# Scheduling of the expert-weight staging and hi/lo split between the Scalar and Vector engines in the attention pipeline

A Trainium2 kernel in raw Bass, reviewed for correctness before it was run.

## The reference

~~~python
import numpy as np
import jax
import jax.numpy as jnp
def _softmax(x, axis=-1):
    return jax.nn.softmax(x, axis=axis)
def _gelu(x):
    return jax.nn.gelu(x, approximate=True)
def _silu(x):
    return jax.nn.silu(x)
def _sigmoid(x):
    return jax.nn.sigmoid(x)
def _layernorm(x, axis=-1, eps=1e-05):
    m = jnp.mean(x, axis=axis, keepdims=True)
    v = jnp.var(x, axis=axis, keepdims=True)
    return (x - m) / jnp.sqrt(v + eps)
def _scatter_add(tgt, idx, src, axis=0):
    return tgt.at[idx].add(src)
def _segment_sum(src, seg, n):
    return jax.ops.segment_sum(src, seg, n)
kernel_name = 'mk_vit_tower_d1_tok_img768_r4_0978e2'
def setup_inputs(seed: int=0):
    np.random.seed(seed)
    _w = jnp.asarray
    def _rec_inputs():
        import jax
        import jax.numpy as jnp
        _rk = jax.random.key(seed)
        x = -0.000356955 + 1 * jax.random.normal(jax.random.fold_in(_rk, 1), (64, 3, 224, 224), jnp.float32)
        return x
    x = _rec_inputs()
    def _L0_tok_setup():
        import jax, jax.numpy as jnp
        import numpy as np
        C, H, W_IMG = (3, 224, 224)
        NP = 14
        PS = H // NP
        D_IN = C * PS * PS
        D = 192
        SEQ = NP * NP + 1
        B = 128
        def _sinusoidal_pos_embed(seq_len, d):
            i = np.arange(seq_len, dtype=np.float64)[:, None]
            j = np.arange(d, dtype=np.float64)[None, :]
            angle = i / np.power(10000.0, (j - j % 2) / d)
            pe = np.where(j % 2 == 0, np.sin(angle), np.cos(angle))
            return jnp.asarray(pe, dtype=jnp.float32)
        key = jax.random.key(seed)
        kx, kw, kc = jax.random.split(key, 3)
        x = jax.random.normal(kx, (B, C, H, W_IMG), dtype=jnp.float32)
        W = jax.random.normal(kw, (D, D_IN), dtype=jnp.float32) * 0.02
        b = jnp.zeros((D,), dtype=jnp.float32)
        class_token = jax.random.uniform(kc, (1, D), dtype=jnp.float32)
        pos_embed = _sinusoidal_pos_embed(SEQ, D)
        return {'x': x, 'W': W, 'b': b, 'class_token': class_token, 'pos_embed': pos_embed}
    _L0_tok_all = _L0_tok_setup()
    _L0_tok_in = {k: v for k, v in _L0_tok_all.items() if k in ('W', 'b', 'class_token', 'pos_embed')}
    del _L0_tok_all
    def _L0_attn_setup():
        import jax, jax.numpy as jnp
        import numpy as np
        HALF_WIN = 6
        def _local_attn(x, w_qkv, w_proj, b_proj, num_heads=12):
            B, N, C = x.shape
            H = num_heads
            D = C // H
            W = 2 * HALF_WIN + 1
            qkv = (x @ w_qkv).reshape(B, N, 3, H, D)
            q, k, v = (qkv[:, :, 0], qkv[:, :, 1], qkv[:, :, 2])
            offs = jnp.arange(-HALF_WIN, HALF_WIN + 1)
            idx = jnp.arange(N)[:, None] + offs[None, :]
            valid = (idx >= 0) & (idx < N)
            idxc = jnp.clip(idx, 0, N - 1)
            k_win = k[:, idxc]
            v_win = v[:, idxc]
            scale = D ** (-0.5)
            scores = jnp.einsum('bnhd,bnwhd->bnhw', q, k_win) * scale
            neg = jnp.asarray(jnp.finfo(scores.dtype).min, scores.dtype)
            scores = jnp.where(valid[None, :, None, :], scores, neg)
            p = jax.nn.softmax(scores, axis=-1)
            out = jnp.einsum('bnhw,bnwhd->bnhd', p, v_win)
            out = out.reshape(B, N, C)
            return out @ w_proj + b_proj
        key = jax.random.key(seed)
        k1, k2, k3 = jax.random.split(key, 3)
        B, N, C = (2, 1024, 192)
        x = jax.random.normal(k1, (B, N, C), dtype=jnp.float32)
        s = 1.0 / np.sqrt(C)
        w_qkv = jax.random.uniform(k2, (C, 3 * C), jnp.float32, -s, s)
        w_proj = jax.random.uniform(k3, (C, C), jnp.float32, -s, s)
        b_proj = jnp.zeros((C,), jnp.float32)
        return {'x': x, 'w_qkv': w_qkv, 'w_proj': w_proj, 'b_proj': b_proj}
    _L0_attn_all = _L0_attn_setup()
    _L0_attn_in = {k: v for k, v in _L0_attn_all.items() if k in ('w_qkv', 'w_proj', 'b_proj')}
    del _L0_attn_all
    def _L0_ffn_setup():
        import jax, jax.numpy as jnp
        import numpy as np
        E, C, F, K = (8, 192, 768, 2)
        key = jax.random.key(seed)
        k0, k1, k2, k3 = jax.random.split(key, 4)
        B, T = (8, 512)
        return {'x': jax.random.normal(k0, (B, T, C), jnp.float32), 'router_w': jax.random.normal(k1, (E, C), jnp.float32) * 0.02, 'w1': jax.random.normal(k2, (E, C, F), jnp.float32) * 0.02, 'b1': jnp.zeros((E, F), jnp.float32), 'w2': jax.random.normal(k3, (E, F, C), jnp.float32) * 0.02, 'b2': jnp.zeros((E, C), jnp.float32)}
    _L0_ffn_all = _L0_ffn_setup()
    _L0_ffn_in = {k: v for k, v in _L0_ffn_all.items() if k in ('router_w', 'w1', 'b1', 'w2', 'b2')}
    del _L0_ffn_all
    return {'x': x, 'L0_tok_W': _L0_tok_in['W'], 'L0_tok_b': _L0_tok_in['b'], 'L0_tok_class_token': _L0_tok_in['class_token'], 'L0_tok_pos_embed': _L0_tok_in['pos_embed'], 'L0_attn_w_qkv': _L0_attn_in['w_qkv'], 'L0_attn_w_proj': _L0_attn_in['w_proj'], 'L0_attn_b_proj': _L0_attn_in['b_proj'], 'L0_ffn_router_w': _L0_ffn_in['router_w'], 'L0_ffn_w1': _L0_ffn_in['w1'], 'L0_ffn_b1': _L0_ffn_in['b1'], 'L0_ffn_w2': _L0_ffn_in['w2'], 'L0_ffn_b2': _L0_ffn_in['b2']}
def reference(x, L0_tok_W, L0_tok_b, L0_tok_class_token, L0_tok_pos_embed, L0_attn_w_qkv, L0_attn_w_proj, L0_attn_b_proj, L0_ffn_router_w, L0_ffn_w1, L0_ffn_b1, L0_ffn_w2, L0_ffn_b2):
    import jax
    import jax.numpy as jnp
    def _L0_tok_ref(x, W, b, class_token, pos_embed):
        import jax, jax.numpy as jnp
        import numpy as np
        C, H, W_IMG = (3, 224, 224)
        NP = 14
        PS = H // NP
        D_IN = C * PS * PS
        D = 192
        SEQ = NP * NP + 1
        B = 128
        def _sinusoidal_pos_embed(seq_len, d):
            i = np.arange(seq_len, dtype=np.float64)[:, None]
            j = np.arange(d, dtype=np.float64)[None, :]
            angle = i / np.power(10000.0, (j - j % 2) / d)
            pe = np.where(j % 2 == 0, np.sin(angle), np.cos(angle))
            return jnp.asarray(pe, dtype=jnp.float32)
        n = x.shape[0]
        p = x.reshape(n, C, NP, PS, NP, PS)
        p = p.transpose(0, 2, 4, 1, 3, 5).reshape(n, NP * NP, D_IN)
        tokens = jnp.einsum('npd,hd->nph', p, W) + b
        cls = jnp.broadcast_to(class_token[None], (n, 1, D))
        tokens = jnp.concatenate([cls, tokens], axis=1)
        return tokens + pos_embed[None]
    def _L0_attn_ref(x, w_qkv, w_proj, b_proj):
        import jax, jax.numpy as jnp
        import numpy as np
        HALF_WIN = 6
        def _local_attn(x, w_qkv, w_proj, b_proj, num_heads=12):
            B, N, C = x.shape
            H = num_heads
            D = C // H
            W = 2 * HALF_WIN + 1
            qkv = (x @ w_qkv).reshape(B, N, 3, H, D)
            q, k, v = (qkv[:, :, 0], qkv[:, :, 1], qkv[:, :, 2])
            offs = jnp.arange(-HALF_WIN, HALF_WIN + 1)
            idx = jnp.arange(N)[:, None] + offs[None, :]
            valid = (idx >= 0) & (idx < N)
            idxc = jnp.clip(idx, 0, N - 1)
            k_win = k[:, idxc]
            v_win = v[:, idxc]
            scale = D ** (-0.5)
            scores = jnp.einsum('bnhd,bnwhd->bnhw', q, k_win) * scale
            neg = jnp.asarray(jnp.finfo(scores.dtype).min, scores.dtype)
            scores = jnp.where(valid[None, :, None, :], scores, neg)
            p = jax.nn.softmax(scores, axis=-1)
            out = jnp.einsum('bnhw,bnwhd->bnhd', p, v_win)
            out = out.reshape(B, N, C)
            return out @ w_proj + b_proj
        return _local_attn(x, w_qkv, w_proj, b_proj)
    def _L0_ffn_ref(x, router_w, w1, b1, w2, b2):
        import jax, jax.numpy as jnp
        import numpy as np
        E, C, F, K = (8, 192, 768, 2)
        B, T, Cc = x.shape
        flat = x.reshape(-1, Cc)
        logits = flat @ router_w.T
        probs = jax.nn.softmax(logits.astype(jnp.float32), axis=-1)
        top_w, top_i = jax.lax.top_k(probs, K)
        top_w = (top_w / top_w.sum(-1, keepdims=True)).astype(x.dtype)
        out = jnp.zeros_like(flat)
        for e in range(E):
            w_e = jnp.sum(top_w * (top_i == e), axis=-1)[:, None]
            h = jax.nn.gelu(flat @ w1[e] + b1[e], approximate=False)
            out = out + w_e * (h @ w2[e] + b2[e])
        return out.reshape(B, T, Cc)
    h = _L0_tok_ref(x, L0_tok_W, L0_tok_b, L0_tok_class_token, L0_tok_pos_embed)
    h = h + _L0_attn_ref(_layernorm(h, axis=-1), L0_attn_w_qkv, L0_attn_w_proj, L0_attn_b_proj)
    h = h + _L0_ffn_ref(_layernorm(h, axis=-1), L0_ffn_router_w, L0_ffn_w1, L0_ffn_b1, L0_ffn_w2, L0_ffn_b2)
    return h
_drawn_inputs = setup_inputs
def setup_inputs(seed=0):
    import zlib
    import numpy as np
    out = dict(_drawn_inputs(seed))
    spreads = {'L0_tok_b': (0.0, 0.1),
     'L0_attn_b_proj': (0.0, 0.1),
     'L0_ffn_b1': (0.0, 0.358),
     'L0_ffn_b2': (0.0, 0.1)}
    factors = {}
    for name, (base, spread) in spreads.items():
        noise = np.random.default_rng([zlib.crc32(name.encode()), seed]).standard_normal(out[name].shape)
        drawn = base * np.exp(spread * noise) if base else spread * noise
        out[name] = jnp.asarray(drawn.astype(out[name].dtype))
    for name, factor in factors.items():
        out[name] = (out[name] * factor).astype(out[name].dtype)
    return out
~~~

## The kernel before

This version deadlocked:

~~~text
DeadlockException: Deadlock detected!
simulate(): machine quiescent with 14 timeline(s) still parked — deadlock:
  core 0 I-10102: parked on SemWait { wait: SyncWait { sync_type: semaphore, id: 135, ant_name: Some("o_lo_set"), wait_mode: sem_ge_imm, wait_value: Some(2), wait_reg: None }, receive_overhead_ns: 12 }
  core 0 I-1428: parked on SemWait { wait: SyncWait { sync_type: semaphore, id: 141, ant_name: Some("aggr2"), wait_mode: sem_ge_imm, wait_value: Some(1), wait_reg: None }, receive_overhead_ns: 35 }
  core 0 I-1430: parked on DeviceAcquire { device: Engine { engine: Pool, component: WAIT_STAGE }, role: OTHER, parts: DeviceParts { mask: 65535, mode: 0 } }
  core 0 I-1432: parked on DeviceAcquire { device: Engine { engine: Pool, component: WAIT_STAGE }, role: OTHER, parts: DeviceParts { mask: 65535, mode: 0 } }
  core 0 I-156: parked on SemWait { wait: SyncWait { sync_type: semaphore, id: 121, ant_name: Some("qk_lo_set"), wait_mode: sem_ge_imm, wait_value: Some(5), wait_reg: None }, receive_overhead_ns: 0 }
  core 0 I-3135: parked on SemWait { wait: SyncWait { sync_type: semaphore, id: 139, ant_name: Some("h2_set"), wait_mode: sem_ge_imm, wait_value: Some(1), wait_reg: None }, receive_overhead_ns: 4 }
  core 0 I-5479: parked on SemWait { wait: SyncWait { sync_type: semaphore, id: 161, ant_name: Some("split_hi"), wait_mode: sem_ge_imm, wait_value: Some(2), wait_reg: None }, receive_overhead_ns: 7 }
[cut]
~~~

Parts that the change does not touch are left out, as marked.

~~~python
from contextlib import ExitStack
import numpy as np
import concourse.bass as bass
from concourse import mybir
F32 = mybir.dt.float32
F16 = mybir.dt.float16
BF16 = mybir.dt.bfloat16
U16 = mybir.dt.uint16
U32 = mybir.dt.uint32
I32 = mybir.dt.int32
ALU = mybir.AluOpType
ACT = mybir.ActivationFunctionType
AX = mybir.AxisListType
IMGS, CHANS, SIDE, NPATCH = 64, 3, 224, 14
PATCH = SIDE // NPATCH
SEQ = NPATCH * NPATCH + 1
D = 192
DIN = CHANS * PATCH * PATCH
KIN = DIN // 128
HEADS, DH = 12, 16
REACH = 6
TOKENS = IMGS * SEQ
WINDOWS, QUERIES, KEYS = 8, 30, 42
TRIO, QUADS = 3, 4
VKEYS, VCOLS = TRIO * KEYS, HEADS * (DH + 1)
SPAN = WINDOWS * QUERIES
ROWS = SPAN // 2
BLOCKS = -(-TOKENS // SPAN)
GROUPS = -(-BLOCKS // 2)
KEY_WIDTH = SPAN + 2 * REACH
H_RING, QK_RING, RING = 6, 3, 4
TAB_PARTS, TAB_ROWS = 110, 440
assert QUERIES + 2 * REACH == KEYS and TRIO * QUADS == HEADS and TAB_ROWS >= SEQ - 1 + SPAN
EXPERTS, FF = 8, 768
MF = FF // 128
WS = 64.0
EPS = 1e-5
MASKED = -1e30
CHOSEN = 2
NUMBER_AT = 2 * D
WEIGHT_AT = NUMBER_AT + 2
PAYLOAD = WEIGHT_AT + 2 * EXPERTS
BATCH = 384
PARTS = BATCH // 128
REGION = TOKENS + BATCH
SPARE = EXPERTS * REGION
BATCHES = (CHOSEN * TOKENS + EXPERTS * (BATCH - 1)) // BATCH
HEAD = (BATCHES - 2) % 4
HEAD += 4 * (HEAD < 3)
THIRD_UP, THIRD_SHIFT = 171, 9
assert PARTS == 3 and all(n * THIRD_UP >> THIRD_SHIFT == n // 3 for n in range((TOKENS + BATCH) // 128 + 1))
STEPS, COUNTS_READ = 26, 13
PART_AT = (0, 5, 11, COUNTS_READ, STEPS)
STACK = [list(range(128)), list(range(128, 192)) + list(range(64)), list(range(64, 192))]
PRODUCTS = [(0, 0, 0), (1, 1, 0), (2, 2, 0), (0, 0, 1), (1, 1, 1)]
def need(eng, sem, value):
    if not isinstance(value, int) or value > 0:
        eng.wait_ge(sem, value)
def need_apart(eng, sem, value, met):
    eng.wait_ge(*met)
    eng.wait_ge(sem, value)
def pipeline(eng, body):
    for t in range(BLOCKS + 9):
        body(t)
def runs(t, behind):
    return behind <= t < BLOCKS + behind
def tile_rows(block, n):
    return max(0, min(ROWS, TOKENS - SPAN * block - ROWS * n))
def groups(t, behind):
    return (t - behind) // 2, (t - behind) % 2 == 0 and runs(t, behind)
PIECES = 3
PIECE_AT = [*range(4, 8), *range(9, BLOCKS, 2)][:PIECES * EXPERTS]
assert len(PIECE_AT) == PIECES * EXPERTS
def expert_piece(t):
    n = PIECE_AT.index(t) if t in PIECE_AT else None
    return (None, None) if n is None else divmod(n, PIECES)
def vit_tower(nc, xt, w_embed, bias_tab, pos, w_qk, w_v, w_p, b_p, router, w1, b1, w2, b2,
              ident, band, above, numbers, token_no, fill, region_at, out):
    sorted_dram = nc.dram_tensor("sorted_scratch", (SPARE + BATCH, PAYLOAD), U16).ap()
    with ExitStack() as ctx:
        def sb(name, shape, dt):
            return ctx.enter_context(nc.sbuf_tensor(name, shape, dt))
        ident16 = sb("ident16", [128, 128], F16)
        w1s = [sb("w1_hi", [128, EXPERTS, 3, FF], F16), sb("w1_lo", [128, EXPERTS, 2, FF], F16)]
        w2s = [sb("w2_hi", [128, EXPERTS, MF, D], F16), sb("w2_lo", [128, EXPERTS, MF, D], F16)]
        b1s = sb("b1s", [128, EXPERTS, MF], F32)
        ones16 = sb("ones16", [128, 128], F16)
        batch_row = sb("batch_row", [1, BATCHES], I32)
        batch_expert = sb("batch_expert", [1, BATCHES], I32)
        attention_part(nc, xt, w_embed, bias_tab, pos, w_qk, w_v, w_p, b_p, router, w1, w2, b1, ident, band,
                       above, token_no, region_at, numbers, fill, ident16, w1s, w2s, b1s, ones16,
                       batch_row, batch_expert, sorted_dram, out)
        experts_part(nc, sorted_dram, batch_row, batch_expert, ident16, w1s, w2s, b1s, b2, out)
def attention_part(nc, xt, w_embed, bias_tab, pos, w_qk, w_v, w_p, b_p, router, w1, w2, b1, ident, band,
                   above, token_no, region_at, numbers, fill, ident16, w1s, w2s, b1s, ones16,
                   batch_row, batch_expert, sorted_dram, out):
    v_handle = nc.dram_tensor("v_scratch", (BLOCKS * SPAN + 2 * REACH, VCOLS), F32)
    v_dram = v_handle.ap()
    tab_dram = nc.dram_tensor("tab_scratch", (TAB_ROWS, D), F32).ap()
    with ExitStack() as ctx:
        def sb(name, shape, dt):
            return ctx.enter_context(nc.sbuf_tensor(name, shape, dt))
        def pb(name, shape, dt):
            return ctx.enter_context(nc.psum_tensor(name, shape, dt))
        def sem(name):
            return ctx.enter_context(nc.semaphore(name))
        identf = sb("identf", [128, 128], F32)
        identb = sb("identb", [128, 128], BF16)
        above16 = sb("above16", [128, 128], F16)
        rank = sb("rank", [ROWS, EXPERTS], F32)
        token_at = sb("token_at", [ROWS, 4], F32)
        band16 = [sb(f"band16_{k}", [128, 2, KEYS], U16) for k in range(2)]
        we = sb("we", [128, KIN, D], F32)
        tab = [sb(f"tab{k}", [ROWS, 2, D], F32) for k in range(2)]
        stage1 = sb("stage1", [128, 3, FF], F32)
        stage2 = sb("stage2", [128, MF, D], F32)
        weights32, weights16 = {"wqk": stage1[:, :, 0:2 * D], "wv": stage2[:, 0:3, :], "wp": stage2[:, 3:6, :]}, {}
        weights32["wr"] = sb("wr32", [128, 3, EXPERTS], F32)[:]
        for name, cols in (("wqk", 2 * D), ("wv", D), ("wp", D), ("wr", EXPERTS)):
            weights16[name] = [sb(name + "_hi", [128, 3, cols], F16), sb(name + "_lo", [128, 2, cols], F16)]
        wqk, wv, wp, wr = weights16.values()
        bp = sb("bp", [128, D], F16)
        half_pow = sb("half_pow", [128, 2], F32)
        eps = sb("eps", [128, 2], F32)
        MAP = [1, BATCHES, EXPERTS]
        region_end = [sb(f"region_end{k}", [128, EXPERTS], F32) for k in range(2)]
        patches = [sb(f"patches{k}", [128, KIN, SPAN], F32) for k in range(2)]
        fill_rows = patches[0][:].rearrange("p a n -> p (a n)")[:, 0:PARTS * PAYLOAD // 2].bitcast(U16).rearrange("p (r c) -> p r c", r=PARTS)
        zero_rows = patches[1][:].rearrange("p a n -> p (a n)")[:, 0:PARTS * D]
        h1 = [sb(f"h1_{k}", [ROWS, 2, D], F32) for k in range(H_RING)]
        st1 = sb("st1", [ROWS, 2, 6], F32)
        mv1 = sb("mv1", [ROWS, 2, 2], F32)
        rs1 = sb("rs1", [ROWS, 2], F32)
        xn1 = sb("xn1", [ROWS, 2, D], F32)
        xs1 = sb("xs1", [ROWS, 2, 2 * D], F16)
        xT1 = sb("xT1", [128, 3, SPAN], F16)
        qk16 = [sb(f"qk16_{k}", [128, 3, 2, KEY_WIDTH], F16) for k in range(QK_RING)]
        k_diag = sb("k_diag", [128, HEADS, 2, KEY_WIDTH], F16)
        v_rows = sb("v_rows", [ROWS, 2, HEADS, DH + 1], F32)
        v_diag = sb("v_diag", [VKEYS, WINDOWS, VCOLS], F32)
        prob = sb("prob", [128, 2, HEADS, KEYS], F32)
        flat = prob[:].rearrange("p n h c -> p (n h c)")
        late = stage1[:].rearrange("p a c -> p (a c)")
        above32 = flat[:, 0:128]
        bp32 = flat[0:64, 256:256 + D]
        table_sizes = [BATCHES * EXPERTS] * 2 + [BATCHES] * 4 + [EXPERTS] * 4 + [EXPERTS + 1, EXPERTS]
        tables = [late[0:1, sum(table_sizes[:n]):sum(table_sizes[:n + 1])] for n in range(len(table_sizes))]
        begun, passed = (a.rearrange("p (b e) -> p b e", e=EXPERTS) for a in tables[0:2])
        sums, number, base, count, ends, first = tables[2:5], tables[5], tables[6], tables[7], tables[10], tables[11]
        count_i, end_i = (a.bitcast(I32) for a in tables[8:10])
        mx = sb("mx", [128, 2, HEADS], F32)
        pT = sb("pT", [VKEYS, 2, QUADS, 128], F32)
        rden = sb("rden", [128, 2, HEADS], F32)
        on = sb("on", [128, 2, D], F32)
        os_ = sb("os", [128, 2, 2 * D], F16)
        oT = sb("oT", [128, 3, SPAN], F16)
        h2 = sb("h2", [ROWS, 2, D], F32)
        st2 = sb("st2", [ROWS, 2, 6], F32)
        mv2 = sb("mv2", [ROWS, 2, 2], F32)
        rs2 = sb("rs2", [ROWS, 2], F32)
        xn2 = sb("xn2", [ROWS, 2, D], F32)
        xT2 = sb("xT2", [128, 2, 3, ROWS], F16)
        payload = sb("payload", [ROWS, 2 * RING, PAYLOAD], U16)
        table_cols = TAB_ROWS // TAB_PARTS * D
        raw = payload[0:TAB_PARTS].rearrange("p r c -> p (r c)")[:, 0:4 * table_cols].bitcast(F32)
        bias_rows, pos_rows = raw[:, 0:table_cols], raw[:, table_cols:2 * table_cols]
        T8 = [ROWS, 4, EXPERTS]
        logit = sb("logit", T8, F32)
        chosen = [sb(f"chosen{k}", T8, F32) for k in range(CHOSEN)]
        scaled = [sb(f"scaled{k}", T8, F32) for k in range(CHOSEN)]
        tmp = sb("tmp", T8, F32)
        marks = sb("marks", T8, F16)
        top, best, second, ratio = (sb(n, [ROWS, 4], F32) for n in ("top", "best", "second", "ratio"))
        place_f = sb("place_f", [ROWS, 4, CHOSEN], F32)
        place = [sb(f"place{k}", [ROWS, 4, CHOSEN], U32) for k in range(RING // 2)]
        near = pb("near", [128, 512], F32)
        token_bank = pb("token_bank", [128, 512], F32)
        far = pb("far", [128, 512], F32)
        mixed = pb("mixed", [128, 512], F32)
        qk = pb("qk", [128, 4, 256], F32)
        scores = pb("scores", [128, 2, 512], F32)
        counts = mixed[0:ROWS, 2 * VCOLS:2 * VCOLS + 5 * EXPERTS].rearrange("p (n e) -> p n e", e=EXPERTS)
        names = ("first_in rows_in tab_set tab_out load_c zero_mem pad_set weights embedded h1_set stats1 aggr1 rstd1 normed1 hi1 lo1 turned1 xT_set qk_done "
                 "qk_hi_set qk_main qk_lo_set k_diag_set v_done v_set v_out v_in norm_done o_hi_set "
                 "max_set scored shifted exp_set prob_turned p_set "
                 "o_lo_set o_turned oT_set proj_done h2_set stats2 aggr2 rstd2 normed2 hi2 lo2 den_set "
                 "pv_done var1 var2 setup1 setup2 turned2 xT2_set routed logit_set step weighed marks_set counted staged split_hi split_lo h2_out "
                 "later_in filled end_set table_step").split()
        s = {n: sem(n) for n in names}
        s_patch = [sem(f"patches_in{k}") for k in range(2)]
        s_tab = [sem(f"tab_in{k}") for k in range(2)]
        s_band = [sem(f"band_in{k}") for k in range(2)]
        s_sent = [sem(f"sent{k}") for k in range(RING)]
        SENT = 16 * 2 * CHOSEN
        KDMA, VDMA = 16 * HEADS, 16 * TRIO
        def key_halves(h, block):
            chunk, at = (1, DH * h) if h < 8 else (2, 64 + DH * (h - 8))
            to = DH * (h % 8)
            return k_diag[to:to + DH, h], qk16[block % QK_RING][at:at + DH, chunk]
        def nth_load(block):
            return 16 * (block // 2 + 1)
        block = ctx.enter_context(nc.Block())
        @block.sync
        def _(sp):
            sp.dma_start(we[:], w_embed).then_inc(s["first_in"], 16)
            for dst, src in ((bias_rows, bias_tab), (pos_rows, pos)):
                sp.dma_start(dst, src).then_inc(s["rows_in"], 16)
# ... lines 208 to 214 left out
                sp.dma_start(tab[block % 2][:], tab_dram[SPAN * block % SEQ:SPAN * block % SEQ + SPAN, :].rearrange("(n p) c -> p n c", n=2))\
                  .then_inc(s_tab[block % 2], 16)
            def load_band(block):
                sp.dma_start(band16[block % 2][:].rearrange("p n c -> p (n c)"), band[block]).then_inc(s_band[block % 2], 16)
            sp.wait_ge(s["tab_set"], 1)
            sp.dma_start(tab_dram.rearrange("(p r) c -> p (r c)", p=TAB_PARTS), bias_rows).then_inc(s["tab_out"], 16)
            sp.wait_ge(s["tab_out"], 16)
            load_tab(0)
            sp.wait_ge(s["zero_mem"], 1)
            for n, row in enumerate((0, 32)):
                sp.dma_start(bp32[row:row + 1, :], b_p).then_inc(s["setup1"], 16)
            sp.wait_ge(s["zero_mem"], 2)
            sp.dma_start(v_dram[0:REACH, :], v_diag[0:REACH, 0, :]).then_inc(s["pad_set"], 16)
            sp.dma_start(v_dram[REACH + BLOCKS * SPAN:, :], v_diag[0:REACH, 0, :]).then_inc(s["pad_set"], 16)
            def body(t):
                g, a = t - 2, t - 4
                if runs(t, 4):
                    sp.wait_ge(s["qk_lo_set"], min(a + 2, BLOCKS))
                    need(sp, s["scored"], 2 * a)
                    for h in range(8):
                        sp.dma_start(*key_halves(h, a)).then_inc(s["k_diag_set"], 16)
                if runs(t, 3):
                    load_band(t - 3)
                if runs(t, 0) and t > 0:
                    need(sp, s["embedded"], t - 1)
                    sp.dma_start(patches[t % 2][:], xt[t]).then_inc(s_patch[t % 2], 16)
                    need(sp, s["h1_set"], t - 1)
                    load_tab(t)
                if runs(t, 2):
                    sp.wait_ge(s["v_set"], g + 1)
                    sp.dma_start(v_dram[REACH + SPAN * g:REACH + SPAN * g + SPAN, :].rearrange("(n p) c -> p n c", n=2),
                                 v_rows[:].rearrange("p n h d -> p n (h d)")).then_inc(s["v_out"], 16)
                if runs(t, 4):
                    if a == 0:
                        sp.wait_ge(s["pad_set"], 32)
                    sp.wait_ge(s["v_out"], 16 * min(a + 2, BLOCKS))
                    need(sp, s["pv_done"], a)
                    for r in range(TRIO):
                        src = bass.AP(v_handle, SPAN * a * VCOLS + r * QUADS * (DH + 1),
                                      [[VCOLS, KEYS], [QUERIES * VCOLS, WINDOWS], [1, QUADS * (DH + 1)]])
                        cols = slice(r * QUADS * (DH + 1), (r + 1) * QUADS * (DH + 1))
                        sp.dma_start(v_diag[r * KEYS:(r + 1) * KEYS, :, cols], src).then_inc(s["v_in"], 16)
                if t == 6:
                    sp.dma_start(b1s[:], b1).then_inc(s["later_in"], 16)
                if t == BLOCKS + 2:
                    sp.wait_ge(s["embedded"], BLOCKS)
                    sp.dma_start(fill_rows, fill).then_inc(s["later_in"], 16)
                if t == BLOCKS - 2:
                    sp.wait_ge(s["split_lo"], PIECES * EXPERTS)
                    sp.dma_start(number, numbers).then_inc(s["later_in"], 16)
                    sp.dma_start(base, region_at[0:1, :]).then_inc(s["later_in"], 16)
            pipeline(sp, body)
            sp.wait_ge(s["zero_mem"], 3)
            sp.dma_start(out[TOKENS:TOKENS + BATCH, :].rearrange("(p r) c -> p (r c)", r=PARTS), zero_rows).then_inc(s["filled"], 16)
            sp.wait_ge(s["later_in"], 64)
            sp.dma_start(sorted_dram[SPARE:SPARE + BATCH, :].rearrange("(p r) c -> p r c", r=PARTS), fill_rows).then_inc(s["filled"], 16)
            sp.wait_ge(s["end_set"], 1)
            for e in range(EXPERTS):
                at = sp.value_load(end_i[0:1, e:e + 1], min_val=e * REGION, max_val=e * REGION + TOKENS)
                sp.dma_start(sorted_dram[bass.ds(at, BATCH), :].rearrange("(p r) c -> p r c", r=PARTS), fill_rows)\
                  .then_inc(s["filled"], 16)
            sp.wait_ge(s["filled"], 16 * (EXPERTS + 2))
        @block.gpsimd
        def _(pool):
            pool.memset(half_pow[:], -0.5)
            pool.memset(eps[:], EPS)
            pool.memset(bp32[:], 0.0)
            pool.memset(bp[:], 0.0).then_inc(s["zero_mem"], 1)
            pool.wait_ge(s["zero_mem"], 1)
            pool.memset(ones16[:], 1.0)
            for e in range(EXPERTS):
                pool.memset(rank[:, e:e + 1], float(EXPERTS - e))
            for a in qk16:
                pool.memset(a[:], 0.0)
            pool.memset(v_diag[:], 0.0)
            pool.memset(v_rows[:], WS)
            pool.memset(k_diag[:], 0.0).then_inc(s["zero_mem"], 1)
            def rsqrt(mv, rs, number, n_th):
                pool.wait_ge(s["aggr" + number], n_th)
                pool.tensor_tensor(mv[:, :, 1], mv[:, :, 1], eps[0:ROWS, :], ALU.add).then_inc(s["var" + number], 1)
                pool.wait_ge(s["var" + number], n_th)
                need(pool, s["normed" + number], n_th - 1)
                pool.tensor_tensor(rs[:], mv[:, :, 1], half_pow[0:ROWS, :], ALU.pow).then_inc(s["rstd" + number], 1)
            def scatter(block, n):
                ring, rows = block // 2 % (RING // 2), tile_rows(block, n)
                for j in range(CHOSEN):
                    at = place[ring][0:rows, 2 * (block % 2) + n, j:j + 1]
                    pool.indirect_dma_start(out=sorted_dram, out_offset=bass.IndirectOffsetOnAxis(ap=at, axis=0),
                                            in_=payload[0:rows, 2 * (block % RING) + n, :], in_offset=None).then_inc(s_sent[block % RING], 16)
            def body(t):
                f, c, d, b = t, t - 4, t - 5, t - 6
                if runs(t, 6):
                    pool.wait_ge(s["hi2"], b + 1)
                    at = 2 * (b % RING)
                    dst = payload[:, at:at + 2, :].bitcast(F16)
                    pool.tensor_tensor(dst[:, :, D:2 * D], xn2[:], dst[:, :, 0:D], ALU.subtract).then_inc(s["lo2"], 1)
                if t == BLOCKS + 2:
                    pool.wait_ge(s["embedded"], BLOCKS)
                    pool.memset(zero_rows, 0.0).then_inc(s["zero_mem"], 1)
                if runs(t, 0):
                    rsqrt(mv1, rs1, "1", f + 1)
                if runs(t, 9):
                    scatter(t - 9, 1)
                if runs(t, 0):
                    pool.wait_ge(s["hi1"], f + 1)
                    need(pool, s["turned1"], f)
                    pool.tensor_tensor(xs1[:, :, D:], xn1[:], xs1[:, :, 0:D], ALU.subtract).then_inc(s["lo1"], 1)
                if runs(t, 5):
                    rsqrt(mv2, rs2, "2", d + 1)
                if runs(t, 8):
                    pool.wait_ge(s["step"], STEPS * ((t - 8) // 2 + 1))
                if runs(t, 4):
                    pool.wait_ge(s["o_hi_set"], c + 1)
                    need(pool, s["o_turned"], c)
                    pool.tensor_tensor(os_[:, :, D:], on[:], os_[:, :, 0:D], ALU.subtract).then_inc(s["o_lo_set"], 1)
                if runs(t, 8):
                    scatter(t - 8, 0)
            pipeline(pool, body)
            for k in range(RING):
                pool.wait_ge(s_sent[k], SENT * len(range(k, BLOCKS, RING)))
        @block.scalar
        def _(act):
            act.wait_ge(s["load_c"], 16 * 8)
            act.copy(ident16[:], identf[:])
            act.copy(identb[:], identf[:])
            act.copy(above16[:], above32).then_inc(s["setup2"], 1)
            for name, w in weights32.items():
                act.mul(weights16[name][0][:], w, WS).then_inc(s["weights"], 1)
            act.wait_ge(s["setup1"], 32)
            for row in (0, 32):
                act.mul(bp[row:row + 1, :], bp32[row:row + 1, :], WS).then_inc(s["weights"], 1)
            def pieces(bank):
                return bank[:].bitcast(F16)[:, 0:6 * ROWS].rearrange("p (n c r) -> p n c r", n=2, c=3)
            def body(t):
                f, g, a, c, d, b = t, t - 1, t - 3, t - 4, t - 5, t - 6
                e, piece = expert_piece(t)
                if piece == 0:
                    if e == 0:
                        act.wait_ge(s["setup2"], 2)
                    need(act, s["split_lo"], PIECES * e)
                    act.dma_start(stage1[:], w1[e]).then_inc(s["staged"], 16)
                    act.dma_start(stage2[:], w2[e]).then_inc(s["staged"], 16)
                if runs(t, 3):
                    act.wait_ge(s["qk_lo_set"], min(a + 2, BLOCKS))
                    need(act, s["scored"], 2 * a)
                    for h in range(8, HEADS):
                        act.dma_start(*key_halves(h, a)).then_inc(s["k_diag_set"], 16)
                if runs(t, 4):
                    act.wait_ge(s["shifted"], 2 * (c + 1))
                    act.activation(flat, flat, ACT.Exp, scale=DH ** -0.5 / (WS * WS)).then_inc(s["exp_set"], 1)
                if runs(t, 6):
                    act.wait_ge(s["normed2"], b + 1)
                    need(act, s_sent[b % RING], SENT * (b // RING))
                    at = 2 * (b % RING)
                    act.copy(payload[:, at:at + 2, 0:D].bitcast(F16), xn2[:]).then_inc(s["hi2"], 1)
                grp, due = groups(t, 8)
                if due:
                    act.wait_ge(s["step"], STEPS * grp + PART_AT[1] + 2)
                    act.activation(ratio[:], second[:], ACT.Exp).then_inc(s["weighed"], 1)
                if runs(t, 1):
                    act.wait_ge(s["turned1"], g + 1)
                    need(act, s["v_done"], g)
                    act.copy(xT1[:].rearrange("p c (n r) -> p n c r", n=2), pieces(token_bank)).then_inc(s["xT_set"], 1)
                if runs(t, 5):
                    act.wait_ge(s["o_turned"], d + 1)
                    need(act, s["proj_done"], d)
                    act.copy(oT[:].rearrange("p c (x q) -> p c x q", q=QUERIES),
                             far[:].bitcast(F16)[:, 0:6 * 128].rearrange("p (c x r) -> p c x r", c=3, r=32)[:, :, :, 0:QUERIES]).then_inc(s["oT_set"], 1)
                if runs(t, 6):
                    act.wait_ge(s["turned2"], b + 1)
                    need(act, s["routed"], b)
                    act.copy(xT2[:].rearrange("p n c r -> p (n c r)"), token_bank[:].bitcast(F16)[:, 0:6 * ROWS]).then_inc(s["xT2_set"], 1)
                if runs(t, 4):
                    need(act, s["pv_done"], c)
                    for n in range(2):
                        act.wait_ge(s["prob_turned"], 2 * c + n + 1)
                        act.copy(pT[:, n].rearrange("p m q -> p (m q)"), scores[0:VKEYS, n, :]).then_inc(s["p_set"], 1)
                if runs(t, 6):
                    act.wait_ge(s["routed"], b + 1)
                    if b % 2 == 0:
                        need(act, s["marks_set"], b // 2)
                    at = 2 * (b % 2)
                    act.mul(logit[:, at:at + 2, :], far[0:ROWS, 0:2 * EXPERTS].rearrange("p (n e) -> p n e", n=2), 1.0 / WS)\
                       .then_inc(s["logit_set"], 1)
                if runs(t, 1):
                    act.wait_ge(s["qk_done"], g + 1)
                    need(act, s["scored"], 2 * (g - 2))
                    act.copy(qk16[g % QK_RING][:, :, 0, REACH:REACH + SPAN], qk[:, 0:3, 0:SPAN]).then_inc(s["qk_hi_set"], 1)
                    act.wait_ge(s["v_done"], g + 1)
                    need(act, s["v_out"], 16 * g)
                    if t == 1:
                        act.wait_ge(s["zero_mem"], 2)
                    act.copy(v_rows[:, :, :, 0:DH], token_bank[0:ROWS, 0:2 * D].rearrange("p (n x e) -> p n x e", n=2, e=DH)).then_inc(s["v_set"], 1)
                if runs(t, 0):
                    act.wait_ge(s["normed1"], f + 1)
                    need(act, s["turned1"], f)
                    act.copy(xs1[:, :, 0:D], xn1[:]).then_inc(s["hi1"], 1)
                if runs(t, 5):
                    act.wait_ge(s["h2_set"], d + 1)
                    at = SPAN * d
                    if d < BLOCKS - 1:
                        act.dma_start(out[at:at + SPAN, :].rearrange("(n p) c -> p n c", n=2), h2[:]).then_inc(s["h2_out"], 16)
                    else:
                        for n in range(2):
                            rows = tile_rows(d, n)
                            act.dma_start(out[at + ROWS * n:at + ROWS * n + rows, :], h2[0:rows, n, :]).then_inc(s["h2_out"], 16)
                if piece == 0:
                    act.wait_ge(s["staged"], 32 * (e + 1))
                    act.mul(w1s[0][:, e, 0, :], stage1[:, 0, :], WS).then_inc(s["split_hi"], 1)
                if piece == 1:
                    act.mul(w1s[0][:, e, 1:3, :], stage1[:, 1:3, :], WS).then_inc(s["split_hi"], 1)
                if piece == 2:
                    act.mul(w2s[0][:, e], stage2[:], WS).then_inc(s["split_hi"], 1)
                if runs(t, 4):
                    act.wait_ge(s["norm_done"], c + 1)
                    need(act, s["o_turned"], c)
                    act.copy(os_[:, :, 0:D], on[:]).then_inc(s["o_hi_set"], 1)
            pipeline(act, body)
            act.wait_ge(s["h2_out"], 16 * (BLOCKS + 1))
        @block.vector
        def _(dve):
            dve.wait_ge(s["rows_in"], 32)
            dve.tensor_tensor(bias_rows, bias_rows, pos_rows, ALU.add).then_inc(s["tab_set"], 1)
            def statistics(h, st, mv, number, n_th):
                need(dve, s["rstd" + number], n_th - 1)
                for n in range(2):
                    ins = dve.bn_stats(st[:, n, :], h[:, n, :])
                ins.then_inc(s["stats" + number], 1)
                need_apart(dve, s["stats" + number], n_th, (s["rows_in"], 32))
                for n in range(2):
                    ins = dve.bn_aggr(mv[:, n, :], st[:, n, :])
                ins.then_inc(s["aggr" + number], 1)
            def normalise(h, mv, rs, xn, number, n_th):
                dve.wait_ge(s["rstd" + number], n_th)
                need(dve, s["lo" + number], n_th - 1)
                for n in range(2):
                    ins = dve.tensor_scalar(xn[:, n, :], h[:, n, :], mv[:, n, 0:1], rs[:, n:n + 1], ALU.subtract, ALU.mult)
                ins.then_inc(s["normed" + number], 1)
            def over_experts(x):
                return x[:].unsqueeze(2).to_broadcast(T8)
            def route_steps(grp, part):
                gk, ring, tiles = grp % 2, grp % (RING // 2), 2 * min(2, BLOCKS - 2 * grp)
                count = [PART_AT[part]]
                def then(ins):
                    count[0] += 1
                    ins.then_inc(s["step"], 1)
                    dve.wait_ge(s["step"], STEPS * grp + count[0])
                def choose(j):
                    then(dve.tensor_reduce(best[:], tmp[:], AX.X, ALU.max))
                    then(dve.tensor_tensor(chosen[j][:], tmp[:], over_experts(best), ALU.is_equal))
                ranks = rank[:].unsqueeze(1).to_broadcast(T8)
                if part == 0:
                    dve.wait_ge(s["logit_set"], min(2 * grp + 2, BLOCKS))
                    then(dve.tensor_reduce(top[:], logit[:], AX.X, ALU.max))
                    then(dve.tensor_tensor(logit[:], logit[:], over_experts(top), ALU.subtract))
                    then(dve.scalar_tensor_tensor(out=tmp[:], in0=logit[:], scalar=0.0, in1=ranks, op0=ALU.is_ge, op1=ALU.mult))
                    choose(0)
                if part == 1:
                    then(dve.scalar_tensor_tensor(out=logit[:], in0=chosen[0][:], scalar=MASKED, in1=logit[:], op0=ALU.mult, op1=ALU.add))
                    then(dve.tensor_reduce(second[:], logit[:], AX.X, ALU.max))
                    then(dve.tensor_tensor(tmp[:], logit[:], over_experts(second), ALU.is_ge))
                    then(dve.tensor_tensor(tmp[:], tmp[:], ranks, ALU.mult))
                    choose(1)
                    dve.tensor_tensor(marks[:], chosen[0][:], chosen[1][:], ALU.add).then_inc(s["marks_set"], 1)
                if part == 2:
                    dve.wait_ge(s["counted"], grp + 1)
                    old, new = region_end[gk], region_end[1 - gk]
                    then(dve.tensor_tensor(tmp[:], counts[:, 0:4, :], old[0:ROWS, :].unsqueeze(1).to_broadcast(T8), ALU.add))
                    then(dve.tensor_tensor(new[0:ROWS, :], counts[:, 4, :], old[0:ROWS, :], ALU.add))
                if part == 3:
                    for j in range(CHOSEN):
# ... lines 486 to 500 left out
            def body(t):
# ... lines 502 to 528 left out
                if due:
                    route_steps(grp, 3)
                e, piece = expert_piece(t)
                if e is not None:
                    dve.wait_ge(s["split_hi"], PIECES * e + piece + 1)
                    if piece == 2:
                        ins = dve.scalar_tensor_tensor(out=w2s[1][:, e], in0=stage2[:], scalar=WS, in1=w2s[0][:, e], op0=ALU.mult, op1=ALU.subtract)
                    else:
                        ins = dve.scalar_tensor_tensor(out=w1s[1][:, e, piece, :], in0=stage1[:, piece, :], scalar=WS, in1=w1s[0][:, e, piece, :],
                                                       op0=ALU.mult, op1=ALU.subtract)
                    ins.then_inc(s["split_lo"], 1)
# ... lines 540 to 611 left out
        def _(pe):
# ... lines 613 to 619 left out
            def body(t):
# ... lines 621 to 637 left out
                if counted:
                    pe.wait_ge(s["marks_set"], grp + 1)
                    pe.wait_ge(s["norm_done"], min(c, BLOCKS))
                    tiles = 2 * min(2, BLOCKS - 2 * grp)
                    for n in range(5):
                        for i in range(min(n + 1, tiles)):
# ... lines 644 to 662 left out
                if runs(t, 6):
# ... lines 664 to 666 left out
                    else:
                        pe.wait_ge(s["v_set"], BLOCKS)
                        pe.wait_ge(s["xT2_set"], b)
                    slot_of = 2 * (b % RING)
# ... lines 671 to 680 left out
                if runs(t, 6):
# ... lines 682 to 684 left out
                    else:
                        pe.wait_ge(s["h2_set"], BLOCKS)
                    for n in range(2):
                        for j, (x, w, half) in enumerate(PRODUCTS):
# ... lines 689 to 746 left out
def experts_part(nc, sorted_dram, batch_row, batch_expert, ident16, w1s, w2s, b1s, b2, out):
    with ExitStack() as ctx:
        def sb(name, shape, dt):
            return ctx.enter_context(nc.sbuf_tensor(name, shape, dt))
        def pb(name, shape, dt):
            return ctx.enter_context(nc.psum_tensor(name, shape, dt))
        def sem(name):
            return ctx.enter_context(nc.semaphore(name))
# ... lines 755 to 772 left out
        SENT = 16 * PARTS
# ... lines 774 to 912 left out
def lay_out(x, L0_tok_W, L0_tok_b, L0_tok_class_token, L0_tok_pos_embed, L0_attn_w_qkv, L0_attn_w_proj,
# ... lines 914 to 918 left out
    tokens[..., 1:] = patches
    tokens = np.concatenate([tokens.reshape(128, KIN, TOKENS), np.zeros((128, KIN, BLOCKS * SPAN - TOKENS), f)], 2)
    xt = tokens.reshape(128, KIN, BLOCKS, SPAN).transpose(2, 0, 1, 3)
    def repeated(a):
        return np.asarray(a)[np.arange(TAB_ROWS) % SEQ].reshape(TAB_PARTS, -1)
# ... lines 924 to 928 left out
    value_order = [(TRIO * m + r) * DH + e for r in range(TRIO) for m in range(QUADS) for e in range(DH)]
    seen = np.empty((BLOCKS, 128, 2, KEYS), bool)
    r, c = np.arange(128)[:, None], np.arange(KEYS)[None]
    for block in range(BLOCKS):
        for n in range(2):
            start = SPAN * block + QUERIES * (4 * n + r // 32)
# ... lines 935 to 940 left out
    return {
# ... lines 942 to 959 left out
        "region_at": np.repeat(REGION * np.arange(EXPERTS, dtype=f)[None], 128, 0),
        "band": band.astype(np.uint16).reshape(BLOCKS, 128, 2 * KEYS),
    }
def kernel(**inputs):
# ... lines 964 to 967 left out
    for name, a in lay_out(**inputs).items():
        a = np.ascontiguousarray(a)
        arrays[f"in_{name}"] = a
        args[name] = nc.dram_tensor(f"in_{name}", a.shape, mybir.dt.from_np(a.dtype), kind="ExternalInput").ap()
    args["out"] = nc.dram_tensor("out_0", (TOKENS + BATCH, D), F32, kind="ExternalOutput").ap()
# ... lines 973 to 976 left out
~~~

## The change

The expert weights are loaded into `stage1`/`stage2` during the attention pipeline and split into fp16 high and low parts, one piece per chosen trip. The Scalar engine now makes each high part one trip before the Vector engine subtracts it to form the low part, by asking for `expert_piece(t + 1)`. The piece list starts with trips 4, 5, 6 and then takes every second trip from 9, so that the staging buffers are free when the next expert's load is issued. This is meant to remove the circular wait between the two engines and keep the split hidden under attention work.

~~~diff
--- before.py
+++ after.py
@@ -68,9 +68,9 @@
     return max(0, min(ROWS, TOKENS - SPAN * block - ROWS * n))
 def groups(t, behind):
     return (t - behind) // 2, (t - behind) % 2 == 0 and runs(t, behind)
 PIECES = 3
-PIECE_AT = [*range(4, 8), *range(9, BLOCKS, 2)][:PIECES * EXPERTS]
+PIECE_AT = [4, 5, 6, *range(9, BLOCKS, 2)][:PIECES * EXPERTS]
 assert len(PIECE_AT) == PIECES * EXPERTS
 def expert_piece(t):
     n = PIECE_AT.index(t) if t in PIECE_AT else None
     return (None, None) if n is None else divmod(n, PIECES)
@@ -346,9 +346,9 @@
             def pieces(bank):
                 return bank[:].bitcast(F16)[:, 0:6 * ROWS].rearrange("p (n c r) -> p n c r", n=2, c=3)
             def body(t):
                 f, g, a, c, d, b = t, t - 1, t - 3, t - 4, t - 5, t - 6
-                e, piece = expert_piece(t)
+                e, piece = expert_piece(t + 1)
                 if piece == 0:
                     if e == 0:
                         act.wait_ge(s["setup2"], 2)
                     need(act, s["split_lo"], PIECES * e)
~~~

## The check

The check is the build for the chip, then a run in the instruction-level simulator with its race detector on. The run must end, and the outputs must be finite and agree with the reference within bounds. The ways it can end:

A. it passes
B. a data race: two accesses to the same memory (SBUF, PSUM or DRAM) that nothing orders, a PSUM bank conflict among them
C. a semaphore race: a wait that different increments can meet, or an increment or clear that is not ordered with a wait and can change what the wait sees
D. deadlock or hang: instructions wait on each other for ever, whether the build finds the cycle, the simulator stops, or the run times out
E. NaN or inf turns up in an output or on the way
F. wrong values: finite, but they differ from the reference by more than the check allows
G. a read of memory that was never written or still holds another tile's data, or an access out of bounds
H. the build refuses the kernel: no space, an operand or instruction that the hardware rules do not allow, or a check of the builder such as low-precision accumulation
I. the chip stops the program with an error

## The review, before the run

**The old cycle.** The five informative parked waits fit trip 5 on Scalar and Vector. Scalar sits at `act.wait_ge(s["h2_set"], d + 1)` with value 1, ahead of its piece-1 multiply. Vector sits at `split_hi` >= 2, ahead of the code that raises `h2_set`. Pool (`aggr2`), PE (`o_lo_set`) and SP (`qk_lo_set`) follow from that.

**Trip walk, new version.** BLOCKS is 53. The list is 4, 5, 6, 9, 11, …, 49, which is 24 entries, so the assert holds. Scalar performs the pieces at trips 3, 4, 5, 8, 10, …, 48.
- Scalar trip 3 raises `split_hi` to 1. The `h2_set` wait is not active there. Vector trip 4 needs 1.
- Scalar trip 4 raises it to 2, again with no `h2_set` wait. Vector trip 5 needs 2, then can raise `h2_set` to 1.
- Scalar trip 5 waits `h2_set` >= 1 and raises `split_hi` to 3. Vector trip 6 needs 3.
- Scalar trip 8 waits `h2_set` >= 4, given by Vector trip 8, and raises 4. Vector trip 9 needs 4.

In general, Vector trip t depends on Scalar trip t-1. `h2_set` for d = t-5 in Vector trip t also agrees with `H_RING` = 6, which holds blocks t to t-5. The circle is open.

**Reuse of the staging buffers.** `need(act, s["split_lo"], PIECES * e)` guards the next load.
- Expert 1: Scalar trip 8 needs 3, reached in Vector trip 6.
- Expert 2: Scalar trip 14 needs 6, reached in Vector trip 13, which needs only Scalar trip 12's piece.
- `split_lo` follows `split_hi`, so Scalar's own reads of the buffers are covered too.
- Dropping trip 7 avoids Scalar trip 6 waiting at its start on Vector trip 6.

**First load.** `stage1`/`stage2` also hold `wqk`, `wv` and `wp`. `act.wait_ge(s["setup2"], 2)` still precedes the DMA, now in trip 3. Scalar gives one increment; the other lies in omitted lines, most plausibly Vector's setup before its loop, since the qk projection needs the low weights at trip 1. This is a wait and not a race, whichever trip it falls in.

**Counts.** `staged` gains 32 per expert and is awaited at `32 * (e + 1)`. No second expert's load can be in flight, so increments of different experts cannot be confused. `split_hi` and `split_lo` each end at 24. SP waits for 24 at trip 51; the last Vector piece is at trip 49, so writing `number` and `base` into `late` (an alias of `stage1`) comes after every read.

**Shapes.** Piece 0 writes `w1s[0][:, e, 0, :]`, piece 1 writes `1:3`, piece 2 writes `w2s[0][:, e]`. The low side uses indices 0 and 1 of a two-chunk tensor. Both engines use the same list shifted by one, so pieces match. `late` needs 1509 floats of 2304.

**Other shared semaphores.** `k_diag_set` is raised by SP and Scalar, but the next block's copies wait `scored` >= 2a, so PE's wait cannot be met early. `v_out`, `h2_out` (54 DMAs) and `filled` count correctly in the visible lines.

**Uninitialised reads, numerics, capacity.** The edit allocates nothing and changes no arithmetic. Apart from the split itself, which reads the high parts, the split weights are not read until the experts part.

**Least trust.** The omitted PE and Vector lines past trip 6, which the deadlocked run never completed. Pool runs `rsqrt(mv2, …)` before `o_lo_set`, so PE must issue the projection of block d before waiting for block c's `o_lo_set`. The tail's `else: pe.wait_ge(s["h2_set"], BLOCKS)` suggests that, in the main trips, PE relies on that Pool order after the projection. The omitted place of the second `setup2` increment is the other weak point.

Chances: A 0.70, B 0.06, C 0.03, D 0.13, E 0.01, F 0.03, G 0.02, H 0.01, I 0.01.

Forecast: A

## The result

The version passed the check. It also gave the right result on a Trainium2 chip.

## Why

**What the earlier run shows.** Vector was parked at `split_hi` >= 2. The printed wait is `dve.wait_ge(s["split_hi"], PIECES * e + piece + 1)`, so this is expert 0, piece 1, which is trip 5 in the old list. A wait for `h2_set` >= 1 is printed only on Scalar, in trip 5 (d = 0): `act.wait_ge(s["h2_set"], d + 1)`.

In Scalar's body that wait stands before `if piece == 1:`. Scalar was therefore held in front of the multiply that raises `split_hi` to 2. `h2` is in SBUF, and no printed Scalar, Pool or SP line raises `h2_set`. The raise must be Vector's, and the stalled counts put its first one behind the split. So Scalar waited for Vector's `h2_set`, and Vector waited for Scalar's piece 1.

The other waits hang off this. Pool stood at `aggr2` >= 1, which comes ahead of its second `o_lo_set` in trip 5. `o_lo_set` >= 2 is by elimination PE's. SP's `qk_lo_set` >= 5 is its trip 7 (a = 3).

**Why the cycle is gone.** With `e, piece = expert_piece(t + 1)`, Scalar runs piece 1 in trip 4, where `runs(t, 5)` is false and no `h2_set` wait exists. Vector's trip 5 finds `split_hi` at 2 and goes on to raise `h2_set`. Piece 2 comes late in Scalar's trip 5, after a wait that can now be met, and Vector needs it in trip 6. Every Vector split thus rests on Scalar's previous trip.

By count, the new list alone would not have helped. Trips 4, 5 and 6 are the same in both lists, so piece 1 would still sit in trip 5 on both engines (not run).

**Buffer reuse.** `need(act, s["split_lo"], PIECES * e)` stands before the next load. Each Vector split first waits for Scalar's matching multiply, so `split_lo` = 3e covers the reads of both engines.
- Expert 1 loads in Scalar's trip 8 and needs the split of Vector's trip 6.
- Expert 2 loads in trip 14 and needs Vector's trip 13. Later experts keep this one-trip distance.

With trip 7 kept in the list, Scalar's trip 6 would have waited at its head for Vector's trip 6. Whether that closes a cycle depends on lines left out (not run).

**First load, one trip earlier.** `stage1` and `stage2` still hold `wqk`, `wv` and `wp` from setup. `act.wait_ge(s["setup2"], 2)` moves with the load to trip 3, so the order does not depend on the trip number. The second increment is not printed; the clean race detector supports that it covers the readers.

**Counts.** Two DMAs add 32 to `staged` per expert, and `32 * (e + 1)` is awaited before the next pair can start. The list has 24 entries ending at 49, so SP's `split_lo` >= 24 at trip 51 is reachable. It keeps `number` and `base`, which alias `stage1`, behind the last split.

**PE order.** Pool asks for `aggr2` before it raises the next `o_lo_set`. If the second statistics read `h2`, as the Pool and PE waits suggest, the passing run shows that PE issues block 0's projection before it waits for `o_lo_set` >= 2.

**Not settled.** No run shown has only one of the two edits, so whether trip 7 had to go is open.

## On a chip

The version gave the right result on a Trainium2 chip, but one run there shows one set of timings only. Two DMAs share `staged`; the Trainium skill, "DMA: Bandwidth & Descriptors", says partial completions of DMAs on one semaphore can add up to a count too early, and the code avoids this because the wait asks for the full 32 per expert and no third load can be in flight. This rests on that skill page and the code; how far the simulator's timing matches the chip's rests on nothing shown.

## The review in hindsight

The forecast was right. The deciding step was the trip walk ending in "In general, Vector trip t depends on Scalar trip t-1", supported by "Scalar trip 4 raises it to 2, again with no `h2_set` wait". It placed waiter and holder in code order first and read the old stall the same way.

Two steps were looser than they look. That "Vector trip t depends on Scalar trip t-1" does not by itself open the circle: a wait on Vector's same trip is safe only if Vector's raise is not behind something later in Scalar's trip. The old stall was such a same-trip wait. The review did this ordering for the splits and left the rest under least trust, which the omitted lines justify.

It also called the unproven part "past trip 6"; by its own reading Vector and Scalar stopped in trip 5, so trip 6 was just as unproven there. The doubt it kept about PE's projection against `o_lo_set` was reasonable, and the passing run answered it.

## What to carry to other kernels

When two in-order engines exchange semaphores inside one pipelined loop body, write down for each wait where it stands in its own body and where its increment stands in the other's; two waits of the same trip, each ahead of the other's increment, deadlock. Moving the producer one trip earlier removes such a cycle only if no wait that stands ahead of it in its new place leads back, so count the first trips one by one. When a producer moves, recheck that its buffer-reuse wait moves with it and is met by an earlier trip of the consumer.
